# A change to a kernel

A Trainium2 kernel in Tile for eight cores. Each change is traced through the code before it is run; then its result is given, and at the end why.

## The inputs

From the reference program:

~~~python
kernel_name = 'mk_seq_postln_d1_jaxref_r4_7d7797'
~~~

The reference program's inputs, by name, type and shape, before any split over the cores:

~~~text
L0_attn_x: bfloat16 [4, 1024, 256]
L0_attn_w_qkv: bfloat16 [768, 256]
L0_attn_b_qkv: bfloat16 [768]
L0_attn_w_out: bfloat16 [256, 256]
L0_attn_b_out: bfloat16 [256]
L0_ffn_router_w: bfloat16 [256, 64]
L0_ffn_router_b: bfloat16 [64]
L0_ffn_w1: bfloat16 [64, 256, 64]
L0_ffn_b1: bfloat16 [64, 64]
L0_ffn_w2: bfloat16 [64, 64, 256]
L0_ffn_b2: bfloat16 [64, 256]
L0_ffn_sw1: bfloat16 [2, 256, 512]
L0_ffn_sb1: bfloat16 [2, 512]
L0_ffn_sw2: bfloat16 [2, 512, 256]
L0_ffn_sb2: bfloat16 [2, 256]
~~~

## The kernel

This version passes the check below.

~~~python
import concourse.bass as bass
from concourse.libnrt import PhysicalAddress, get_dma_mask_from_physical
from concourse import mybir
F32 = mybir.dt.float32
BF16 = mybir.dt.bfloat16
F16 = mybir.dt.float16
AF = mybir.ActivationFunctionType
ALU = mybir.AluOpType
AX = mybir.AxisListType.X
ENG = mybir.EngineType
P = 128
def chip_of(arm):
    rank = arm.logical % 8
    pas = {}
    for pnc in range(8):
        pa = PhysicalAddress(arm.pa.node_id, arm.pa.rid, pnc)
        assert pa.to_logical() - pa.to_logical() % 8 == arm.logical - rank
        pas[pa.to_logical() % 8] = pa
    assert len(pas) == 8 and pas[rank].pnc == arm.pa.pnc
    return rank, pas
def input_shard_spec():
    return {"L0_attn_x": (("core_a", "core_b"), None, None)}
def kernel(tc, ins, outs):
    nc = tc.nc
    def to_rank0(cc, every, mine, dst, sems):
        for arm in tc.SwitchCoreId([ENG.Pool, ENG.SP]):
            rank, pas = chip_of(arm)
            masks = [get_dma_mask_from_physical(pas[r].phys, pas[0].phys) for r in range(8)]
            cc.remote_dma(
                every[:, rank, :],
                mine[:],
                remote_sem=sems[rank // 4],
                pid=pas[0].pnc,
                routing_id=pas[0].rid,
                dma_engine_mask=masks[rank],
            )
            if rank == 0:
                for i, sem in enumerate(sems):
                    ranks = slice(4 * i, 4 * i + 4)
                    cc.wait_inc(sem, sum(bin(m).count("1") for m in masks[ranks]), acquire=[every[:, ranks, :]])
                    nc.sync.dma_start(out=dst[:, ranks, :], in_=every[:, ranks, :])
    out = outs[0]
    x = ins["L0_attn_x"][:, :, :].rearrange("o s d -> (o s) d")
    with (
        tc.sbuf_pool(name="const", bufs=1) as cp,
        tc.sbuf_pool(name="work", bufs=3) as wp,
        tc.psum_pool(name="psm", bufs=2) as psm,
        tc.psum_pool(name="pse", bufs=3) as pse,
        tc.psum_pool(name="pso", bufs=1) as pso,
        tc.manual_schedule(),
    ):
        ident = cp.tile([P, P], BF16, name="ident")
        warm = cp.tile([P, 512], BF16, name="warm")
        nc.vector.memset(warm[:], 0.0)
        nc.vector.memset(ident[:], 1.0)
        nc.gpsimd.affine_select(
            out=ident[:], in_=ident[:], compare_op=ALU.is_equal, fill=0.0, base=0, pattern=[[-1, P]], channel_multiplier=1
        )
        brqk = cp.tile([36, 4, 32], BF16, name="brqk")
        nc.vector.memset(brqk[:], 0.0)
        nc.vector.memset(brqk[0:4, :, 16:17], 1.0)
        wTp = cp.tile([P, 2, 2, 16, 32], BF16, name="wTp")
        nc.vector.memset(wTp[:, :, :, :, 16:32], 0.0)
        hv = nc.vector.partition_id() % 2
        idf = cp.tile([P, P], F16, name="idf")
        ngp = cp.tile([P, 4, 4, 4, 32], F16, name="ngp")
        va = cp.tile([P, 8, 16, 17], F16, name="va")
        pXs = [cp.tile([P, 2, n, 2, P], F16, name=f"pX{i}") for i, n in enumerate((4, 4, 2, 2))]
        mhalf = cp.tile([P, 2], F32, name="mhalf")
        epst = cp.tile([P, 1], F32, name="epst")
        cwT = cp.tile([66, 512], BF16, name="cwT")
        xs = cp.tile([P, 8, 256], BF16, name="xs")
        xres0 = cp.tile([P, 256], BF16, name="xres0")
        xa = x.rearrange("(a r) d -> r a d", a=2)
        wqkv = cp.tile([P, 6, 256], BF16, name="wqkv")
        wo = cp.tile([P, 2, 256], BF16, name="wo")
        brow = cp.tile([40, P], BF16, name="brow")
        bvc = cp.tile([P, 2, 1], BF16, name="bvc")
        bo_row = cp.tile([1, 256], BF16, name="bo_row")
        rw = cp.tile([P, 2, 64], BF16, name="rw")
        rb_bc = cp.tile([P, 64], BF16, name="rb_bc")
        w1s = cp.tile([P, 2, 64, 64], BF16, name="w1s")
        w2s = cp.tile([P, 32, 256], BF16, name="w2s")
        sw1s = cp.tile([P, 2, 2, 512], BF16, name="sw1s")
        sw2s = cp.tile([P, 2, 4, 256], BF16, name="sw2s")
        b2s = cp.tile([66, 256], BF16, name="b2s")
        scr = cp.tile([P, 1], BF16, name="scr")
        bqkv = ins["L0_attn_b_qkv"]
        wv = ins["L0_attn_w_qkv"][:, :].rearrange("(t p) d -> p t d", p=P)
        nc.scalar.dma_start(out=wqkv[:, 0:3:2, :], in_=wv[:, 0:3:2, :])
        nc.scalar.dma_start(out=xs[:, 0:2, :], in_=xa[0:P, :, :])
        nc.scalar.activation(scr[:], warm[:, 0:1], AF.Exp)
        h = nc.sync.partition_id() % 2
        nc.sync.dma_start(
            out=xs[:, 2:5, :], in_=x[bass.ds(128 + h * 512, 384), :].rearrange("(t p) d -> p t d", p=P)
        )
        nc.sync.dma_start(
            out=xs[:, 5:8, :], in_=x[bass.ds(640 - h * 512, 384), :].rearrange("(t p) d -> p t d", p=P)
        )
        nc.sync.dma_start(out=wqkv[:, 1:4:2, :], in_=wv[:, 1:4:2, :])
        nc.sync.dma_start(out=wqkv[:, 4:6, :], in_=wv[:, 4:6, :])
        nc.gpsimd.dma_start(out=brqk[0:4, :, 0:16], in_=bqkv[256:512].rearrange("(u j d) -> u j d", j=4, d=16))
        nc.gpsimd.dma_start(out=brqk[32:36, :, 0:16], in_=bqkv[0:256].rearrange("(u j d) -> u j d", j=4, d=16))
        nc.gpsimd.tensor_copy(idf[:], ident[:])
        nc.gpsimd.memset(ngp[:].rearrange("p u t j c -> p (u t j c)"), 0.0)
        nc.gpsimd.memset(va[:, :, :, 16:17], 1.0)
        nc.gpsimd.memset(mhalf[:], -0.5)
        nc.gpsimd.memset(epst[:], 1e-5)
        for pX in pXs:
            nc.gpsimd.memset(pX[:].rearrange("p j k u q -> p (j k u) q")[:, :, 64:128], 0.0)
        nc.gpsimd.memset(cwT[64:66, :], 1.0)
        nc.sync.dma_start(out=wo[:], in_=ins["L0_attn_w_out"][:, :].rearrange("(t p) d -> p t d", p=P))
        nc.sync.dma_start(out=bvc[:], in_=bqkv[512:768].rearrange("(k p o) -> p k o", p=P, o=1))
        nc.sync.dma_start(out=bo_row[:], in_=ins["L0_attn_b_out"][:].rearrange("(o d) -> o d", o=1))
        for a in range(2):
            nc.sync.dma_start(out=xres0[a * 64 : a * 64 + 64, :], in_=xa[bass.ds(h * 64, 64), a, :])
        nc.sync.dma_start(out=rw[:], in_=ins["L0_ffn_router_w"][:, :].rearrange("(p k) e -> p k e", k=2))
        nc.sync.dma_start(out=rb_bc[:], in_=ins["L0_ffn_router_b"][:].partition_broadcast(P))
        nc.sync.dma_start(out=brow[0:32, :], in_=ins["L0_ffn_b1"][:, :].rearrange("(m e) h -> m (e h)", e=2))
        nc.sync.dma_start(out=brow[32:40, :], in_=ins["L0_ffn_sb1"][:, :].rearrange("s (c p) -> (s c) p", p=P))
        nc.sync.dma_start(out=sw1s[:], in_=ins["L0_ffn_sw1"][:, :, :].rearrange("s (p k) h -> p s k h", k=2))
        nc.sync.dma_start(out=sw2s[:], in_=ins["L0_ffn_sw2"][:, :, :].rearrange("s (c p) d -> p s c d", p=P))
        nc.sync.dma_start(out=b2s[0:64, :], in_=ins["L0_ffn_b2"][:, :])
        nc.sync.dma_start(out=b2s[64:66, :], in_=ins["L0_ffn_sb2"][:, :])
        w1v = ins["L0_ffn_w1"][:, :, :].rearrange("e (p k) h -> p k e h", k=2)
        w2v = ins["L0_ffn_w2"][:, :, :].rearrange("e h d -> (e h) d").rearrange("(m p) d -> p m d", p=P)
        for i in range(4):
            for k in range(2):
                nc.sync.dma_start(out=w1s[:, k, i * 16 : i * 16 + 16, :], in_=w1v[:, k, i * 16 : i * 16 + 16, :])
            nc.sync.dma_start(out=w2s[:, i * 8 : i * 8 + 8, :], in_=w2v[:, i * 8 : i * 8 + 8, :])
        wTv = cp.tile([P, 2, 256], BF16, name="wTv")
        woT = cp.tile([P, 2, 256], BF16, name="woT")
        xT = cp.tile([P, 2, 1024], BF16, name="xT")
        xTo = cp.tile([P, 2, P], BF16, name="xTo")
        bcol = cp.tile([P, 40], F32, name="bcol")
        bqk = cp.tile([P, 8], F32, name="bqk")
        pw = pso.tile([P, 512], F32, name="pw", tag="o")
        def warm_up(n, w=512):
            for _ in range(n):
                nc.tensor.matmul(pw[:, 0:w], lhsT=warm[:, 0:P], rhs=warm[:, 0:w], start=True, stop=True)
        def w_copy(cp_, src, k, half):
            cp_(
                wTp[:, k, :, 8 * half : 8 * half + 8, 0:16],
                src.rearrange("p (s a d) -> p s a d", s=2, d=16),
            )
        def w_first():
            for k in range(2):
                pt = pse.tile([P, 256], BF16, name="pt", tag="e")
                for s in range(2):
                    nc.tensor.transpose(pt[:, s * P : s * P + P], wqkv[:, 2 * s, k * P : k * P + P], ident[:])
                w_copy(nc.scalar.copy if k == 0 else nc.vector.tensor_copy, pt[:], k, 0)
        def w_rest():
            pt = pso.tile([P, 2, 2, 256], BF16, name="ptr", tag="o")
            for k in range(2):
                for i, t in enumerate((1, 3, 4, 5)):
                    nc.tensor.transpose(
                        pt[:, i // 2, k, i % 2 * P : i % 2 * P + P], wqkv[:, t, k * P : k * P + P], ident[:]
                    )
            def qk():
                for k in range(2):
                    w_copy(nc.scalar.copy, pt[:, 0, k, :], k, 1)
            def v():
                nc.scalar.copy(wTv[:], pt[:, 1, :, :])
            return qk, v
        def x_transposes(t0, t1, px):
            for k in range(2):
                for t in range(t0, t1):
                    nc.tensor.transpose(
                        px[k][:, (t - t0) * P : (t - t0) * P + P], xs[:, t, k * P : k * P + P], ident[:]
                    )
        warm_up(4)
        warm_up(1, 256)
        w_first()
        pxa = pse.tile([P, 2, 256], BF16, name="pxa", tag="e")
        x_transposes(0, 2, [pxa[:, 0, :], pxa[:, 1, :]])
        warm_up(1)
        nc.vector.tensor_copy(xT[:, :, 0:256], pxa[:])
        nc.vector.tensor_copy(
            xTo[:].rearrange("p k (a s r) -> p k a s r", a=2, s=1),
            xT[:, :, 0:256].rearrange("p k (a s r) -> p k a s r", a=2, s=2)[:, :, :, bass.ds(hv, 1), :],
        )
        pxb = [psm.tile([P, 2, 1024], BF16, name="pxb", tag="m")[:, 0, 0:384] for _ in range(2)]
        x_transposes(2, 5, pxb)
        nc.scalar.copy(xT[:, 0, 256:640], pxb[0])
        nc.vector.tensor_copy(xT[:, 1, 256:640], pxb[1])
        warm_up(1, 256)
        pb_ = pso.tile([P, 1024], BF16, name="pb_", tag="o")
        nc.tensor.transpose(pb_[:, 0:36], brqk[:].rearrange("r j c -> r (j c)"), ident[0:36, 0:36])
        nc.vector.tensor_copy(bqk[:, 4:8], pb_[:, 0:4])
        nc.vector.tensor_scalar(bqk[:, 0:4], pb_[:, 32:36], 0.25, None, ALU.mult)
        def x_others():
            pxc = [psm.tile([P, 2, 1024], BF16, name="pxc", tag="m")[:, 0, 0:384] for _ in range(2)]
            x_transposes(5, 8, pxc)
            nc.scalar.copy(xT[:, 0, 640:1024], pxc[0])
            nc.vector.tensor_copy(xT[:, 1, 640:1024], pxc[1])
        qa = cp.tile([P, 4, 512], F16, name="qa")
        qb = cp.tile([P, 4, 512], F16, name="qb")
        kT = cp.tile([P, 4, 1024], F16, name="kT")
        kT8 = kT[:].rearrange("p u (t k) -> p u t k", k=P)
        def q_proj(u, eng=None):
            pq = pse.tile([P, 512], F32, name="pq", tag="e")
            for k in range(2):
                lq = wTp[:, k, 0, 4 * u : 4 * u + 4, :].rearrange("p a d -> p (a d)")
                nc.tensor.matmul(
                    pq[:, 0:P], lhsT=lq, rhs=xTo[:, k, :], start=(k == 0), stop=False, skip_group_check=True
                )
                nc.tensor.matmul(
                    pq[:, P:512], lhsT=lq, rhs=xT[:, k, 256:640], start=False, stop=(k == 1), skip_group_check=True
                )
            if eng == "dve":
                nc.vector.tensor_scalar(qa[:, u, 0:256], pq[:, 0:256], 0.25, bqk[:, u : u + 1], ALU.mult, ALU.add)
                return lambda: nc.scalar.activation(
                    qa[:, u, 256:512], pq[:, 256:512], AF.Identity, bias=bqk[:, u : u + 1], scale=0.25
                )
            else:
                nc.scalar.activation(qa[:, u, :], pq[:], AF.Identity, bias=bqk[:, u : u + 1], scale=0.25)
        def k_proj(u, c, pool=pse, tag="e", dve=False):
            pk = pool.tile([P, 512], F32, name="pk", tag=tag)
            for k in range(2):
                nc.tensor.matmul(
                    pk[:],
                    lhsT=wTp[:, k, 1, 4 * u : 4 * u + 4, :].rearrange("p a d -> p (a d)"),
                    rhs=xT[:, k, c * 512 : c * 512 + 512],
                    start=(k == 0),
                    stop=(k == 1),
                )
            kb = bqk[:, 4 + u : 5 + u]
            dst = kT[:, u, c * 512 : c * 512 + 512]
            if dve:
                return lambda: nc.vector.tensor_scalar(dst, pk[:], kb, None, ALU.add)
            nc.scalar.activation(dst, pk[:], AF.Identity, bias=kb)
        def v_proj(c, pool=pse, tag="e", copy=nc.scalar.copy):
            pv = pool.tile([P, 2, 256], F32, name="pv", tag=tag)
            for i in range(2):
                for k in range(2):
                    nc.tensor.matmul(
                        pv[:, i, :],
                        lhsT=xT[:, k, (2 * c + i) * P : (2 * c + i) * P + P],
                        rhs=wTv[:, k, :],
                        start=(k == 0),
                        stop=(k == 1),
                    )
            copy(
                va[:, 2 * c : 2 * c + 2, :, :].rearrange("p t a d -> p (t a) d")[:, :, 0:16],
                pv[:].rearrange("p t (a d) -> p (t a) d", d=16),
            )
        bvb = cp.tile([P, 2, P], BF16, name="bvb")
        bo2 = cp.tile([P, 256], F32, name="bo2")
        res = cp.tile([P, 4, 256], F32, name="res")
        ones = cp.tile([1, P], BF16, name="ones")
        nc.gpsimd.memset(ones[:], 1.0)
        nc.gpsimd.tensor_copy(bvb[:], bvc[:].to_broadcast([P, 2, P]))
        def side_consts():
            po = pse.tile([P, 1024], BF16, name="po", tag="e")
            for t in range(2):
                for k in range(2):
                    nc.tensor.transpose(
                        po[:, k * 256 + t * P : k * 256 + t * P + P], wo[:, t, k * P : k * P + P], ident[:]
                    )
            nc.scalar.copy(woT[:].rearrange("p k d -> p (k d)"), po[:, 0:512])
        def side_consts3():
            pbc = pso.tile([P, 1024], BF16, name="pbc", tag="o")
            nc.tensor.transpose(pbc[:, 0:40], brow[:], ident[0:40, 0:40])
            nc.vector.tensor_copy(bcol[:], pbc[:, 0:40])
        def side_consts2():
            def part(n):
                if n == 0:
                    st["pbv"] = pse.tile([P, 512], F32, name="pbv", tag="e")
                pbv = st["pbv"]
                if n < 2:
                    nc.tensor.matmul(
                        pbv[:, 0:256], lhsT=bvb[:, n, :], rhs=woT[:, n, :], start=(n == 0), stop=False, skip_group_check=True
                    )
                    return
                nc.tensor.matmul(pbv[:, 0:256], lhsT=ones[:], rhs=bo_row[:], start=False, stop=True, skip_group_check=True)
                nc.vector.tensor_copy(bo2[:], pbv[:, 0:256])
                nc.gpsimd.tensor_tensor(res[:, 0, :], xres0[:], bo2[:], ALU.add)
                for t in range(1, 4):
                    nc.gpsimd.tensor_tensor(res[:, t, :], xs[:, t + 1, :], bo2[:], ALU.add)
            st = {}
            return [lambda n=n: part(n) for n in range(3)]
        mB = cp.tile([P, 2, 4, 2], F32, name="mB")
        mC = cp.tile([64, 2, 2, 4], F32, name="mC")
        ob = cp.tile([P, 4, 256], F16, name="ob")
        keep_busy = [False]
        def busy(dst):
            if keep_busy[0]:
                nc.tensor.matmul(dst, lhsT=warm[:, 0:P], rhs=warm[:, 0 : dst.shape[1]], start=True, stop=True)
        def max_steps(c, g):
            def far(jj, part, end=()):
                ka = 256 + 384 * part
                ps = psm.tile([P, 2, 512], F32, name="psx", tag="m")
                def mm(ui, j2):
                    r = (2 * jj + j2) * 32
                    if ui == 0 and j2 == 0:
                        busy(ps[:, 0, 0:384])
                    nc.tensor.matmul(
                        ps[ui * 64 : ui * 64 + 64, j2, 0:384],
                        lhsT=qa[r : r + 32, 2 * g + ui, 0:64],
                        rhs=kT[r : r + 32, 2 * g + ui, ka : ka + 384],
                        start=True,
                        stop=True,
                        tile_position=(r, ui * 64),
                    )
                def fin():
                    nc.vector.tensor_reduce(
                        mB[:, g, 2 * jj : 2 * jj + 2, part], ps[:, :, 0:384], AX, ALU.max, negate=True
                    )
                    for f in end:
                        f()
                return [lambda ui=ui, j2=j2: mm(ui, j2) for ui in range(2) for j2 in range(2)], fin
            def far_end():
                nc.vector.tensor_tensor(mB[:, g, :, 0], mB[:, g, :, 0], mB[:, g, :, 1], ALU.min)
            def far_end2():
                for ui in range(2):
                    nc.vector.tensor_copy(mC[:, g, ui, :], mB[ui * 64 : ui * 64 + 64, g, :, 0])
            def near_end():
                nc.vector.tensor_tensor(
                    ngp[0:64, 2 * g : 2 * g + 2, 0, :, 16],
                    ngp[0:64, 2 * g : 2 * g + 2, 0, :, 16],
                    mC[:, g, :, :],
                    ALU.min,
                )
            def near(u, jj, end=()):
                ps = psm.tile([P, 2, 2, 256], F32, name="ps1", tag="m")
                def mm(t2, j2):
                    t = 2 * c + t2
                    r = (2 * jj + j2) * 32
                    if t2 == 0 and j2 == 0:
                        busy(ps[:, 0, :, :].rearrange("p t k -> p (t k)")[:, 0 : 384 - 128 * c])
                    nc.tensor.matmul(
                        ps[:, j2, t2, :].rearrange("p (a k) -> p a k", a=2),
                        lhsT=qa[r : r + 32, u, t * P : t * P + P],
                        rhs=kT8[r : r + 32, u, 0 : t + 2 : t + 1, :],
                        start=True,
                        stop=True,
                    )
                def fin():
                    nc.vector.tensor_reduce(
                        ngp[:, u, 2 * c : 2 * c + 2, 2 * jj : 2 * jj + 2, 16].rearrange("p t j -> p j t"),
                        ps[:],
                        AX,
                        ALU.max,
                        negate=True,
                    )
                    for f in end:
                        f()
                return [lambda t2=t2, j2=j2: mm(t2, j2) for t2 in range(2) for j2 in range(2)], fin
            u0, u1 = 2 * g, 2 * g + 1
            if c == 0:
                fars = [lambda jj=jj, part=part: far(jj, part) for jj in range(2) for part in range(2)]
                if g == 0:
                    steps = [lambda: near(u0, 0), lambda: near(u0, 1), lambda: near(u1, 0)] + fars[:3]
                    steps += [lambda: far(1, 1, (far_end,)), lambda: near(u1, 1, (far_end2, near_end))]
                else:
                    steps = [lambda u=u, jj=jj: near(u, jj) for u, jj in ((u0, 0), (u0, 1), (u1, 1), (u1, 0))]
                    steps += [fars[0], fars[2], fars[1], lambda: far(1, 1, (far_end, far_end2, near_end))]
                return steps
            return [lambda u=u, jj=jj: near(u, jj) for u in (u0, u1) for jj in range(2)]
        def weave(*parts, n=2):
            queues = [list(mms) for mms, _ in parts]
            while any(queues):
                for q in queues:
                    for f in q[0:n]:
                        f()
                    del q[0:n]
            for _, fin in parts:
                fin()
        def max_insert(c, g, by_dve=False):
            q = slice(c * 256, c * 256 + 256)
            if by_dve:
                pgt = pse.tile([P, 2, 2, P], F16, name="pgt", tag="e")
                for ui in range(2):
                    for t2 in range(2):
                        nc.tensor.transpose(
                            pgt[:, ui, t2, :], ngp[:, 2 * g + ui, 2 * c + t2, :, :].rearrange("p j c -> p (j c)"), idf[:]
                        )
                nc.vector.tensor_tensor(
                    qb[:, 2 * g : 2 * g + 2, q],
                    pgt[:].rearrange("p u t q -> p u (t q)"),
                    qa[:, 2 * g : 2 * g + 2, q],
                    ALU.add,
                )
                return
            pg = pse.tile([P, 2, 256], F32, name="pg", tag="e")
            for ui in range(2):
                u = 2 * g + ui
                nc.tensor.matmul(
                    pg[:, ui, :],
                    lhsT=idf[:],
                    rhs=qa[:, u, q],
                    start=(ui == 0),
                    stop=False,
                    skip_group_check=True,
                )
                for t2 in range(2):
                    nc.tensor.matmul(
                        pg[:, ui, t2 * P : t2 * P + P],
                        lhsT=ngp[:, u, 2 * c + t2, :, :].rearrange("p j c -> p (j c)"),
                        rhs=idf[:],
                        start=False,
                        stop=True,
                        skip_group_check=True,
                    )
            nc.scalar.copy(qb[:, 2 * g : 2 * g + 2, c * 256 : c * 256 + 256], pg[:])
        last_pT = [None]
        wide = [False]
        def scores(pieces, pX=None):
            w = sum(q1 - q0 for _, _, _, q0, q1 in pieces[0])
            if wide[0]:
                psw = psm.tile([P, 2, 512], F32, name="psw", tag="m")
                ps = [psw[:, j2, :] for j2 in range(2)]
            else:
                ps = [pse.tile([P, 512], F32, name="ps2", tag="e")[:] for _ in range(2)]
            if pX is None:
                pT = wp.tile([P, 2, 512], F16, name="pT", bufs=6)
                dst = [pT[:, j2, 0:w] for j2 in range(2)]
            else:
                pT = pX
                dst = [pX[:, j2, :, :, 0:64].rearrange("p k u q -> p (k u) q") for j2 in range(2)]
            is_wide = wide[0]
            if pX is None:
                last_pT[0] = pT
            def mm(i, j2, off):
                j, u, kt, q0, q1 = pieces[j2][i]
                nc.tensor.matmul(
                    ps[j2][:, off : off + q1 - q0],
                    lhsT=kT[j * 32 : j * 32 + 32, u, kt * P : kt * P + P],
                    rhs=qb[j * 32 : j * 32 + 32, u, q0:q1],
                    start=True,
                    stop=True,
                )
            mms = []
            off = 0
            for i in range(len(pieces[0])):
                for j2 in range(2):
                    mms.append(lambda i=i, j2=j2, off=off: mm(i, j2, off))
                off += pieces[0][i][4] - pieces[0][i][3]
            def fin():
                if is_wide:
                    if pX is None:
                        nc.scalar.activation(pT[:, :, 0:w], psw[:, :, 0:w], AF.Exp)
                    else:
                        nc.scalar.activation(
                            pX[:].rearrange("p j k u q -> p j (k u) q")[:, :, :, 0:64],
                            psw[:, :, 0:w].rearrange("p j (a q) -> p j a q", q=64),
                            AF.Exp,
                        )
                else:
                    for j2 in range(2):
                        src = ps[j2][:, 0:w]
                        if pX is not None:
                            src = src.rearrange("p (a q) -> p a q", q=64)
                        nc.scalar.activation(dst[j2], src, AF.Exp)
            return pT, (mms, fin)
        def attend_steps(c, g):
            st = {}
            own = [(2 * c + t2 + 1, (2 * c + t2) * P) for t2 in range(2)]
            def views():
                if "pos" not in st:
                    pos = pso.tile([P, 512], F32, name="pos", tag="o")
                    st["pos"] = pos
                    st["pov"] = pos[:, 0:272].rearrange("p (t a d) -> p t a d", t=2, a=8)
                return st["pov"]
            def near_s(u, jj):
                st[u, jj], step = scores(
                    [
                        [(j, u, 0, c * 256, c * 256 + 256)] + [(j, u, kt, q0, q0 + P) for kt, q0 in own]
                        for j in (2 * jj, 2 * jj + 1)
                    ]
                )
                return step
            def near_v(u, jj):
                first = "pos" not in st
                pov = views()
                pA = st[u, jj]
                for j2 in range(2):
                    j = 2 * jj + j2
                    for t2 in range(2):
                        for i, kt in enumerate((0, own[t2][0])):
                            nc.tensor.matmul(
                                pov[:, t2, (u % 2) * 4 + j, :],
                                lhsT=pA[:, j2, i * 256 + t2 * P : i * 256 + t2 * P + P],
                                rhs=va[:, kt, 4 * u + j, :],
                                start=first,
                                stop=False,
                                skip_group_check=True,
                            )
                            first = False
            def far_s(jj, kts):
                st["x", jj, kts], step = scores(
                    [
                        [(j, 2 * g + ui, kt, 0, 64) for kt in kts for ui in range(2)]
                        for j in (2 * jj, 2 * jj + 1)
                    ],
                    pXs[jj if len(kts) == 4 else 2 + jj],
                )
                return step
            def far_v(jj, kts):
                pov = views()
                pX = st["x", jj, kts]
                for j2 in range(2):
                    j = 2 * jj + j2
                    for i, kt in enumerate(kts):
                        for ui in range(2):
                            nc.tensor.matmul(
                                pov[:, 0, ui * 4 + j, :],
                                lhsT=pX[:, j2, i, ui, :],
                                rhs=va[:, kt, 4 * (2 * g + ui) + j, :],
                                start=False,
                                stop=False,
                                skip_group_check=True,
                            )
            def close():
                pov = views()
                rd = wp.tile([P, 2, 8], F32, name="rd")
                obv = ob[:, 2 * c : 2 * c + 2, g * P : g * P + P].rearrange("p t (a d) -> p t a d", d=16)
                nc.vector.reciprocal(rd[:], pov[:, :, :, 16])
                nc.vector.tensor_tensor(
                    obv, pov[:, :, :, 0:16], rd[:].unsqueeze(3).to_broadcast([P, 2, 8, 16]), ALU.mult
                )
            u0, u1 = 2 * g, 2 * g + 1
            order = [(u0, g if c == 0 else 1), (u0, 1 - g if c == 0 else 0), (u1, 1), (u1, 0)]
            if c == 0:
                order += [(1, (2, 3, 4, 5)), (0, (2, 3, 4, 5)), (1, (6, 7)), (0, (6, 7))]
            pairs = []
            for a, b in order:
                if isinstance(b, tuple):
                    pairs.append((lambda a=a, b=b: far_s(a, b), lambda a=a, b=b: far_v(a, b)))
                else:
                    pairs.append((lambda a=a, b=b: near_s(a, b), lambda a=a, b=b: near_v(a, b)))
            return pairs, close
        oT = cp.tile([P, 2, 512], F16, name="oT")
        x1 = cp.tile([P, 4, 256], F16, name="x1")
        x1T = cp.tile([P, 2, 512], F16, name="x1T")
        mine0 = cp.tile([P, 2, 256], BF16, name="mine0")
        every0 = cp.tile([P, 8, 2, 256], BF16, name="every0")
        mine1 = [cp.tile([P, 256], BF16, name=f"mine1{t2}") for t2 in range(2)]
        every1 = [cp.tile([P, 8, 256], BF16, name=f"every1{t2}") for t2 in range(2)]
        cwd = [nc.dram_tensor(f"cwd{c}", [64, 256], BF16) for c in range(2)]
        cwb = [cp.tile([P, 32, 256], BF16, name=f"cwb{c}") for c in range(2)]
        def layernorm(dst, y):
            n = y.shape[1]
            st = wp.tile([P, n, 6], F32, name=f"st{n}")
            mv = wp.tile([P, n, 2], F32, name=f"mv{n}")
            for i in range(n):
                nc.vector.bn_stats(st[:, i, :], y[:, i, :])
            for i in range(n):
                nc.vector.bn_aggr(mv[:, i, :], st[:, i, :])
            rs = wp.tile([P, n], F32, name=f"rs{n}")
            ve = wp.tile([P, n], F32, name=f"ve{n}")
            nc.vector.tensor_scalar(ve[:], mv[:, :, 1], 1e-5, None, ALU.add)
            nc.gpsimd.tensor_tensor(rs[:], ve[:], mhalf[:, 0:n], ALU.pow)
            def finish():
                for i in range(n):
                    nc.vector.tensor_scalar(
                        dst[:, i, :], y[:, i, :], mv[:, i, 0:1], rs[:, i : i + 1], ALU.subtract, ALU.mult
                    )
            return finish
        def post_steps(c):
            ts = (2 * c, 2 * c + 1)
            sl = slice(c * 256, c * 256 + 256)
            st = {}
            pool, tag = pse, "e"
            def p1():
                if c == 0:
                    pto = pso.tile([P, 2, 2, P], F16, name="pto", tag="o")
                else:
                    pto = pool.tile([P, 2, 2, P], F16, name="pto", tag=tag)
                for t in ts:
                    for k in range(2):
                        nc.tensor.transpose(pto[:, k, t % 2, :], ob[:, t, k * P : k * P + P], idf[:])
                nc.vector.tensor_copy(oT[:, :, sl], pto[:].rearrange("p k t q -> p k (t q)"))
            def p2():
                pa = pool.tile([P, 2, 256], F32, name="pa", tag=tag)
                for t in ts:
                    for k in range(2):
                        nc.tensor.matmul(
                            pa[:, t % 2, :],
                            lhsT=oT[:, k, t * P : t * P + P],
                            rhs=woT[:, k, :],
                            start=(t % 2 == 0 and k == 0),
                            stop=(k == 1),
                            skip_group_check=True,
                        )
                y = wp.tile([P, 2, 256], F32, name="y", bufs=1)
                nc.vector.tensor_tensor(y[:], pa[:], res[:, 2 * c : 2 * c + 2, :], ALU.add)
                st["norm"] = layernorm(x1[:, 2 * c : 2 * c + 2, :], y[:])
            def p3():
                ptx = pool.tile([P, 2, 2, P], F16, name="ptx", tag=tag)
                for t in ts:
                    for k in range(2):
                        nc.tensor.transpose(
                            ptx[:, k, t % 2, :], x1[:, t, :].rearrange("p (c k) -> p k c", k=2)[:, k, :], idf[:]
                        )
                nc.vector.tensor_copy(x1T[:, :, sl], ptx[:].rearrange("p k t q -> p k (t q)"))
            def r1():
                pl = pool.tile([P, 2, 64], F32, name="pl", tag=tag)
                for t2 in range(2):
                    t = 2 * c + t2
                    for k in range(2):
                        nc.tensor.matmul(
                            pl[:, t2, :],
                            lhsT=x1T[:, k, t * P : t * P + P],
                            rhs=rw[:, k, :],
                            start=(k == 0),
                            stop=(k == 1),
                        )
                lg = wp.tile([P, 2, 64], F32, name="lg", bufs=2)
                nc.vector.tensor_tensor(lg[:], pl[:], rb_bc[:].unsqueeze(1).to_broadcast([P, 2, 64]), ALU.add)
                m8 = wp.tile([P, 2, 8], F32, name="m8")
                for t2 in range(2):
                    nc.vector.max(m8[:, t2, :], lg[:, t2, :])
                dl = wp.tile([P, 2, 64], F32, name="dl", bufs=2)
                nc.vector.tensor_tensor(dl[:], lg[:], m8[:, :, 0:1].to_broadcast([P, 2, 64]), ALU.subtract)
                z = wp.tile([P, 2, 64], F32, name="z", bufs=2)
                for t2 in range(2):
                    nc.vector.match_replace(z[:, t2, :], m8[:, t2, :], lg[:, t2, :], -3.0e38)
                sel = wp.tile([P, 2, 64], F32, name="sel", bufs=2)
                nc.vector.tensor_tensor(sel[:], z[:], lg[:], ALU.not_equal)
                st["dl"], st["sel"] = dl, sel
            def r2():
                sel = st["sel"]
                th = wp.tile([P, 2, 64], F32, name="th", bufs=2)
                nc.scalar.activation(th[:], st["dl"][:], AF.Tanh, scale=0.5)
                de = wp.tile([P, 2, 64], F32, name="de", bufs=2)
                nc.vector.tensor_scalar(de[:], th[:], -1.0, 1.0, ALU.mult, ALU.add)
                nc.vector.reciprocal(de[:], de[:])
                em = wp.tile([P, 2, 64], F32, name="em", bufs=2)
                nc.vector.scalar_tensor_tensor(em[:], th[:], 1.0, sel[:], ALU.add, ALU.mult)
                sm = wp.tile([P, 2], F32, name="sm")
                for t2 in range(2):
                    nc.vector.scalar_tensor_tensor(
                        em[:, t2, :], em[:, t2, :], 1.0, de[:, t2, :], ALU.mult, ALU.mult, accum_out=sm[:, t2 : t2 + 1]
                    )
                rc = wp.tile([P, 2], F32, name="rc")
                nc.vector.reciprocal(rc[:], sm[:])
                cw = wp.tile([P, 2, 64], BF16, name="cw")
                for t2 in range(2):
                    nc.vector.tensor_scalar(cw[:, t2, :], em[:, t2, :], rc[:, t2 : t2 + 1], None, ALU.mult)
                st["cw"] = cw
            def r3():
                pc = pse.tile([P, 2, P], BF16, name="pc", tag="e")
                for t2 in range(2):
                    nc.tensor.transpose(pc[0:64, t2, :], st["cw"][:, t2, :], ident[:])
                nc.vector.tensor_copy(
                    cwT[0:64, c * 256 : c * 256 + 256], pc[0:64, :, :].rearrange("p t q -> p (t q)")
                )
                nc.sync.dma_start(out=cwd[c][:, :], in_=cwT[0:64, c * 256 : c * 256 + 256])
                cv = cwd[c][:, :].rearrange("(m e) t -> e m t", e=2)
                for m0, m1 in ((0, 4), (4, 16), (16, 32)):
                    for e in range(2):
                        nc.sync.dma_start(
                            out=cwb[c][e * 64 : e * 64 + 64, m0:m1, :], in_=cv[e, m0:m1, :].partition_broadcast(64)
                        )
            return [p1, p2, p3, r1, r2, r3, lambda: st["norm"]()]
        def ffn_steps(c):
            sl = slice(c * 256, c * 256 + 256)
            st = {}
            last = c == 1
            def one(grp, mid=None):
                shared = grp < 2
                ph = psm.tile([P, 4, 256], F32, name="ph", tag="m")
                for i in range(4):
                    mi = 4 * (grp - 2) + i
                    for k in range(2):
                        if shared:
                            lhsT = sw1s[:, grp, k, i * P : i * P + P]
                        else:
                            lhsT = w1s[:, k, 2 * mi : 2 * mi + 2, :].rearrange("p e h -> p (e h)")
                        nc.tensor.matmul(ph[:, i, :], lhsT=lhsT, rhs=x1T[:, k, sl], start=(k == 0), stop=(k == 1))
                hs = wp.tile([P, 4, 256], BF16, name="hs", bufs=10)
                for i in range(4):
                    bi = 32 + 4 * grp + i if shared else 4 * (grp - 2) + i
                    nc.scalar.activation(hs[:, i, :], ph[:, i, :], AF.Silu, bias=bcol[:, bi : bi + 1])
                    if i == 0 and mid:
                        mid()
                st[grp] = hs
            def mul(grp):
                if grp >= 2:
                    hs = st[grp]
                    m0 = 4 * (grp - 2)
                    n = 2 if last and grp == 9 else 4
                    for i in range(0, 4, n):
                        nc.vector.tensor_tensor(
                            hs[:, i : i + n, :], hs[:, i : i + n, :], cwb[c][:, m0 + i : m0 + i + n, :], ALU.mult
                        )
            def two(grp, tiles=(0, 1)):
                if grp == 0:
                    if c == 0:
                        acc = pso.tile([P, 2, 256], F32, name="acc", tag="o")
                        st["acc"] = [acc[:, 0, :], acc[:, 1, :]]
                        st["all"] = acc
                    else:
                        st["acc"] = [pse.tile([P, 256], F32, name=f"acc{t2}", tag="e")[:] for t2 in range(2)]
                acc = st["acc"]
                order = [(t2, i) for t2 in tiles for i in range(4)]
                if grp == 0 and c == 0:
                    order.sort(key=lambda x: x[1])
                for t2, i in order:
                    w2 = sw2s[:, grp, i, :] if grp < 2 else w2s[:, 4 * (grp - 2) + i, :]
                    nc.tensor.matmul(
                        acc[t2],
                        lhsT=st[grp][:, i, t2 * P : t2 * P + P],
                        rhs=w2,
                        start=(grp == 0 and i == 0 and (t2 == 0 or c == 1)),
                        stop=(grp == 9 and i == 3),
                        skip_group_check=True,
                    )
                for t2 in tiles:
                    if grp == 2:
                        t = 2 * c + t2
                        nc.tensor.matmul(
                            acc[t2],
                            lhsT=cwT[:, t * P : t * P + P],
                            rhs=b2s[:],
                            start=False,
                            stop=False,
                            skip_group_check=True,
                        )
                    if grp == 1 and c == 1:
                        nc.tensor.matmul(
                            acc[t2], lhsT=idf[:], rhs=x1[:, 2 + t2, :], start=False, stop=False, skip_group_check=True
                        )
            def close(t2=None):
                if c == 0:
                    z2 = wp.tile([P, 2, 256], F32, name="y", bufs=1)
                    nc.vector.tensor_tensor(z2[:], st["all"][:], x1[:, 0:2, :], ALU.add)
                    layernorm(mine0[:], z2[:])()
                else:
                    y = st["acc"][t2]
                    s1 = wp.tile([P, 6], F32, name="s1")
                    v1 = wp.tile([P, 2], F32, name="v1")
                    sd = wp.tile([P, 1], F32, name="sd")
                    nc.vector.bn_stats(s1[:], y)
                    nc.vector.bn_aggr(v1[:], s1[:])
                    nc.scalar.activation(sd[:], v1[:, 1:2], AF.Sqrt, bias=epst[:, 0:1])
                    nc.vector.reciprocal(sd[:], sd[:])
                    nc.vector.tensor_scalar(mine1[t2][:], y, v1[:, 0:1], sd[:, 0:1], ALU.subtract, ALU.mult)
            return [lambda mid=None, i=i: one(i, mid) for i in range(10)], [lambda i=i: mul(i) for i in range(10)], two, close
        of = out[:, :, :].rearrange("b s d -> (b s) d")
        o4 = of.rearrange("(r t p) d -> p r t d", r=8, t=4)
        o64 = of.rearrange("(b s q p) d -> s p b q d", b=4, s=2, q=8)
        mx = max_steps(0, 0) + max_steps(0, 1) + max_steps(1, 0) + max_steps(1, 1)
        k_proj(0, 0)
        q0_rest = q_proj(0, "dve")
        x_others()
        k_proj(1, 0)
        weave(mx[0]())
        q_proj(1)
        weave(mx[1]())
        k_proj(0, 1)
        q0_rest()
        k_proj(1, 1)
        weave(mx[2]())
        w_qk, w_v = w_rest()
        w_qk()
        w_v()
        weave(mx[3]())
        q_proj(2)
        weave(mx[4]())
        v_proj(0)
        weave(mx[5]())
        k_proj(2, 0)
        weave(mx[6]())
        q_proj(3)
        weave(mx[7]())
        k_proj(3, 0)
        pA = post_steps(0)
        pB = post_steps(1)
        eat, closes = [], {}
        for c, g in ((0, 0), (0, 1), (1, 0), (1, 1)):
            pairs, close = attend_steps(c, g)
            eat += pairs
            closes[len(eat) - 1] = close
        bias = side_consts2()
        fill = {
            1: [lambda: v_proj(1, pso, "o")],
            3: [lambda: v_proj(2, pso, "o")],
            5: [lambda: v_proj(3)],
            8: [side_consts],
            9: bias,
            0: [side_consts3],
            6: [lambda: max_insert(0, 1)],
            11: [lambda: max_insert(1, 0)],
        }
        if True:
            mms, fin8 = mx[8]()
            weave((mms, lambda: None))
            k_proj(2, 1, pso, "o")
            fin8()
            weave(mx[9]())
            max_insert(0, 0)
            k_proj(3, 1)
            weave(mx[10]())
            keep_busy[0] = True
            done = 0
            def values(n):
                nonlocal done
                while done <= n:
                    eat[done][1]()
                    if done in closes:
                        closes[done]()
                    done += 1
            for i in range(14):
                parts = [eat[i][0]()]
                if i > 0:
                    parts.insert(0, mx[10 + i]())
                weave(*parts, n=16 if i < 6 else 2)
                values({3: -1, 10: 7, 11: 7, 12: 9, 13: 11}.get(i, i - 3))
                for f in fill.get(i, []):
                    f()
            def pair(i):
                parts = []
                for n in range(2):
                    wide[0] = n == 1
                    parts.append(eat[i + n][0]())
                weave(*parts)
            pair(14)
            values(12)
            pair(16)
            values(15)
            pair(18)
            max_insert(1, 1, True)
            pA[0]()
            pair(20)
            pA[1]()
            values(17)
            pw2 = pse.tile([P, 512], F32, name="pw2", tag="e")
            def more(n):
                for _ in range(n):
                    nc.tensor.matmul(pw2[:], lhsT=warm[:, 0:P], rhs=warm[:], start=True, stop=True)
            more(1)
            pair(22)
            values(19)
            pA[6]()
            more(3)
            values(21)
            pA[2]()
            values(23)
            nc.scalar.activation(scr[:], last_pT[0][:, 0, 0:1], AF.Silu)
            pA[3]()
        with tc.collective(
            replica_groups=[list(range(8))], shared_outs=[every0[:], every1[0][:], every1[1][:]], sems=5
        ) as cc:
            recv = cc.sems
            oneA, mulA, twoA, closeA = ffn_steps(0)
            oneB, mulB, twoB, closeB = ffn_steps(1)
            one = oneA + oneB
            mul = mulA + mulB
            two = [lambda i=i: twoA(i) for i in range(10)] + [lambda i=i: twoB(i) for i in range(6)]
            after = {1: [pB[0], two[0]], 2: [pA[5]], 3: [pB[1]], 4: [pB[6]], 5: [two[1]]}
            after |= {7: [mul[2], mul[3], two[2], pB[2]], 8: [mul[4], two[3], mul[5], pB[3]]}
            after |= {9: [two[4], mul[6], pB[4], two[5], mul[7]], 10: [two[6], mul[8]]}
            after |= {11: [two[7], mul[9], pB[5]], 12: [two[8]]}
            after |= {13: [mul[12], two[9]]}
            after |= {14: [mul[13], two[10]], 15: [mul[14], two[11]], 16: [mul[15], two[12]]}
            after |= {i: [mul[i - 1], two[i - 4]] for i in (17, 18)}
            after |= {19: [mul[18], mul[19], two[15]]}
            for i in range(20):
                one[i](pA[4] if i == 0 else None)
                for f in after.get(i, []):
                    f()
                if i == 13:
                    closeA()
                    cc.remote_dma_broadcast_einops(
                        every0[:], mine0[:], remote_sem=recv[0], repeat="R p t d -> S p R t d"
                    )
                    cc.wait_inc(recv[0], 16, acquire=[every0[:]])
                    nc.sync.dma_start(out=o4[:, :, 1, :], in_=every0[:, :, 1, :])
                    for s in range(2):
                        for q in range(2):
                            nc.sync.dma_start(
                                out=o64[s, :, :, q, :],
                                in_=every0[s * 64 : s * 64 + 64, :, 0, :].rearrange("p (b h) d -> p h b d", b=4)[
                                    :, q, :, :
                                ],
                            )
            nc.scalar.activation(scr[:], epst[:], AF.Sqrt)
            for grp, t2 in ((6, 0), (7, 0), (8, 0), (9, 0), (6, 1), (7, 1), (8, 1), (9, 1)):
                twoB(grp, (t2,))
                if grp == 9:
                    closeB(t2)
                    to_rank0(cc, every1[t2], mine1[t2], o4[:, :, 2 + t2, :], recv[1 + 2 * t2 : 3 + 2 * t2])
~~~

## The check

Each version is built for the chip and then run in the instruction-level simulator with its race detector on. The run must end, and the outputs must be finite and agree with the reference within bounds. A version can fail by a data race, a semaphore race, a deadlock, NaN or inf, wrong values, a read of memory that it has not written, or a refusal by the build. The simulator fills memory that was never written with NaN and refuses most reads of bytes that still belong to an earlier tile. Tile gives a tile its slot at its first write; tiles of one tag take their slots in the order in which the code first writes them, while other ready work may be reordered; a deadlock over slots is found when the kernel is built.

## Change 1, to the kernel above

~~~diff
--- before.py
+++ after.py
@@ -735,8 +735,10 @@
                     nc.vector.bn_stats(s1[:], y)
                     nc.vector.bn_aggr(v1[:], s1[:])
                     nc.scalar.activation(sd[:], v1[:, 1:2], AF.Sqrt, bias=epst[:, 0:1])
+                    yc = wp.tile([P, 256], F32, name="yc", bufs=1)
+                    nc.vector.tensor_scalar(yc[:], y, v1[:, 0:1], None, ALU.subtract)
                     nc.vector.reciprocal(sd[:], sd[:])
-                    nc.vector.tensor_scalar(mine1[t2][:], y, v1[:, 0:1], sd[:, 0:1], ALU.subtract, ALU.mult)
+                    nc.vector.tensor_scalar(mine1[t2][:], yc[:], sd[:, 0:1], None, ALU.mult)
             return [lambda mid=None, i=i: one(i, mid) for i in range(10)], [lambda i=i: mul(i) for i in range(10)], two, close
         of = out[:, :, :].rearrange("b s d -> (b s) d")
         o4 = of.rearrange("(r t p) d -> p r t d", r=8, t=4)
~~~

### Trace

1. The diff has one hunk, in `closeB`, the c == 1 branch.
   - New tile `yc`, [128, 256] F32, pool `wp`, `bufs=1`, 1024 bytes per partition.
   - New VectorE `tensor_scalar` reading PSUM `y` and `v1[:, 0:1]`, writing `yc`, placed between the Sqrt issue and `reciprocal`.
   - The final `tensor_scalar` now reads `yc` and `sd`, with one operation, and still writes `mine1[t2]`. No semaphore, PSUM tag or index changes.

2. Arithmetic. Before: `(y - mean) * (1/std)` in one instruction. After: `yc = y - mean`, then `yc * sd`. The Trainium skill states FP32 compute inside VectorE, and `yc` is F32, so no narrower rounding enters between the operations. Output is still BF16 in `mine1`. `None` with a single op is the form already seen in `tensor_scalar(ve[:], mv[:, :, 1], 1e-5, None, ALU.add)`. Values agree to fp32 precision.

3. Operand legality. The first new op has one PSUM tensor input, [128, 256] F32, inside one bank, plus a [P, 1] F32 scalar from SBUF; the output is SBUF. At most one tensor input is in PSUM. The second op is SBUF to SBUF, F32 to BF16, all starting at partition 0. Neither has two SBUF tensor inputs, and no VectorE instruction in this kernel has two that start in different quadrants, so the quadrant hang does not apply.

4. Who writes before whom? For t2 = 0: `bn_stats` writes `s1`, `bn_aggr` writes `v1`, ScalarE reads `v1[:, 1:2]` and writes `sd`. `yc` is written over all 256 columns from `y` and `v1[:, 0:1]`; then `reciprocal` waits for ScalarE; then `yc` and `sd` are read. VectorE's pipeline alone does not make same-engine read-after-write safe, but the accesses are on pool tiles, whose dependencies Tile records and orders. `yc` and `v1` therefore need no hand-written wait. No unwritten byte is read.

5. Does `bufs=1` close a cycle? The order is `twoB(9, (0,))`, `closeB(0)`, `to_rank0` for t2 = 0, four `twoB` calls for t2 = 1, then `closeB(1)`. The second `yc` needs the first released by its only reader, the VectorE multiply into `mine1[0]`. That multiply precedes it on VectorE and waits only on `sd` of t2 = 0. It waits on nothing from t2 = 1, so no cycle exists.

6. PSUM hold. `y` is `st["acc"][t2]`, one of two separate `pse` tiles under tag "e". Its last reader moves earlier, to the subtraction. t2 = 1 matmuls target the other tile and thus another bank, so the VectorE read of acc0 does not share their bank. `mine1[t2]` is still fully written before `remote_dma` reads it.

7. SBUF space must be added in bytes, each tile rounded up to 32.
   - `const` through `scr`: ident 256, warm 1024, brqk 256, wTp 4096, idf 256, ngp 4096, va 4352, pXs 12288, mhalf and epst 64, cwT 1024, xs 4096, xres0 512, wqkv 3072, wo 1024, brow 256, bvc 32, bo_row 512, rw 256, rb_bc 128, w1s 16384, w2s 16384, sw1s 4096, sw2s 4096, b2s 512, scr 32: 79104.
   - wTv, woT 2048; xT 4096; xTo 512; bcol 160; bqk 32; qa, qb 8192; kT 8192; bvb 512; bo2 1024; res 4096; ones 256; mB, mC 128: running 108352.
   - ob, oT, x1, x1T 8192; mine0 1024; every0 8192; mine1 1024; every1 8192; cwb 32768: 167744.
   - `work`: pT 12288, rd 192, st2 192, mv2, rs2, ve2 288, y 2048, the seven two-buffer [P, 2, 64] tiles 7168, m8 192, sm and rc 192, cw 768, hs 20480, s1, v1, sd 288: 44096.
   - Before: 211840. After: 212864.

8. Is that within the limit? The Trainium skill gives 224 KiB less 16 KiB of descriptor scratch, about 208 KiB, which is 212992. The sum leaves 128 bytes. Small reservations made by the builder are not printed; anything above 128 bytes would turn this into a refusal. On the printed figures it fits.

9. Weighing. Ordering, values, legality and slot reuse all close. The riskiest new access is the write of `yc` into its single slot on the second call, closed by the earlier VectorE multiply into `mine1[0]`. The only remaining exposure is the 128-byte space margin, a possible refusal rather than a shown one. The forecast is a pass.

Verdict before the run: it passes the check (chance of passing: 76 in 100).

### Result

The version was refused by the build.

~~~text
ValueError: Not enough space for pool "work" with 44.0625 kb per partition, max_allocated=0 in MemoryType.SB. There was 44.03125 kb per partition left
Pool allocated at kernel.py:58
~~~

## Trying a fix

Step 8 named this exposure. Step 7's work sum, 44096 + 1024 = 45120 bytes, is the message's 44.0625 kb; 44.03125 kb left is 45088, 32 bytes short, because 160 bytes beyond step 7's const total are taken. Sharing the single-buffer tag "y", 2048 bytes and idle by then, supplies them.

~~~diff
--- before.py
+++ after.py
@@ -736,5 +736,5 @@
                     nc.vector.bn_aggr(v1[:], s1[:])
                     nc.scalar.activation(sd[:], v1[:, 1:2], AF.Sqrt, bias=epst[:, 0:1])
-                    yc = wp.tile([P, 256], F32, name="yc", bufs=1)
+                    yc = wp.tile([P, 256], F32, name="y", bufs=1)
                     nc.vector.tensor_scalar(yc[:], y, v1[:, 0:1], None, ALU.subtract)
                     nc.vector.reciprocal(sd[:], sd[:])
~~~

The work pool returns to 44096 bytes, 43.0625 kb, under the 44.03125 kb left. The new risk is slot reuse: `z2` of `closeA` is the previous tile under "y", and its last VectorE read comes before `closeB(0)`; the second `yc` waits only for the first multiply. No cycle appears, and [P, 256] fits the wider slot. A later fault hidden by the refusal is the small remaining risk. Chance of passing: 95 in 100.

The patched version passed the check.

The pass confirms that sharing the "y" slot brings `work` within the space, and that the split subtraction and multiply give accepted values; the patched version was not run on a chip. The fault is cured and both parts of the change stay. Given up is a separate slot for `yc`, whose first write now also waits for the last read of `z2`. The run does not show what accounts for the 160 bytes, which may equally be a slightly lower limit.

## Why change 1 failed

The deciding rule is in the message: a pool whose slots exceed the space left is refused. A tile under a new name and without `tag=` gets slots of its own, while tiles of one tag share them at the size of the largest. The slot sizes come from the code.

Before the change, `work` had 992 bytes spare. The new name asked for 1024.

On a chip. The build refuses this version, so no program exists and nothing reaches a chip.

The trace in hindsight. Step 8 went wrong. The sum of 212864 bytes from step 7 is right for the printed tiles, but "On the printed figures it fits" took the limit to be exactly 212992. The Trainium skill gives only about 208 KiB usable, and the step itself said that anything reserved above 128 bytes would mean a refusal.

What the code showed beforehand was a new 1024-byte slot that left a margin of 128 bytes under a rounded limit. That could not support closing the step.

Step 9 inherited the error: it set space aside as "a possible refusal rather than a shown one" and forecast a pass. Steps 2 to 6 concern ordering, operands and values. The refused build ran none of that; the patched version, with the same two instructions, passed and so bears out their outcome.

To carry over. When a change adds a tile under a new name to a nearly full SBUF, add up all pools in bytes, and do not take a remainder of a hundred bytes or so under an approximate 208 KiB as proof that it fits, since the space really left may be slightly smaller.
